# A change to a kernel

A Trainium2 kernel in raw Bass for eight cores. Each change is traced through the code before it is run; then its result is given, and at the end why.

## The inputs

From the reference program:

~~~python
kernel_name = 'mk_seq_preln_d1_jaxref_1024_ed2715'
def setup_inputs(seed: int = 0):
    np.random.seed(seed)
    _w = jnp.asarray
    def _L0_attn_setup():
        import jax, jax.numpy as jnp
        import numpy as np
        B, S, E, H = (2, 2048, 1024, 16)
        D = E // H
        key = jax.random.key(seed)
        ks = jax.random.split(key, 8)
        hidden_states = jax.random.normal(ks[0], (B, S, E), dtype=jnp.float32)
        Wq = jax.random.normal(ks[1], (E, E), dtype=jnp.float32) * 0.02
        Wk = jax.random.normal(ks[2], (E, E), dtype=jnp.float32) * 0.02
        Wv = jax.random.normal(ks[3], (E, E), dtype=jnp.float32) * 0.02
        bq = jnp.zeros((E,), jnp.float32)
        bk = jnp.zeros((E,), jnp.float32)
        bv = jnp.zeros((E,), jnp.float32)
        eye = jnp.eye(E, dtype=jnp.float32)
        Wfq = eye + jax.random.normal(ks[4], (E, E), dtype=jnp.float32) * 0.02
        Wfk = eye + jax.random.normal(ks[5], (E, E), dtype=jnp.float32) * 0.02
        bfq = jnp.zeros((E,), jnp.float32)
        bfk = jnp.zeros((E,), jnp.float32)
        return dict(hidden_states=hidden_states, Wq=Wq, bq=bq, Wk=Wk, bk=bk, Wv=Wv, bv=bv, Wfq=Wfq, bfq=bfq, Wfk=Wfk, bfk=bfk)
    _L0_attn_in = _L0_attn_setup()
    def _L0_ffn_setup():
        import jax, jax.numpy as jnp
        import numpy as np
        HIDDEN = 1024
        INNER = 4096
        def _weight_quant(w):
            scale = 1.0 / jnp.clip(jnp.mean(jnp.abs(w)), 1e-05)
            wq = jnp.clip(jnp.round(w * scale), -1.0, 1.0) / scale
            return w + jax.lax.stop_gradient(wq - w)
        def _act_quant(x):
            scale = 127.0 / jnp.clip(jnp.max(jnp.abs(x), axis=-1, keepdims=True), 1e-05)
            xq = jnp.clip(jnp.round(x * scale), -128.0, 127.0) / scale
            return x + jax.lax.stop_gradient(xq - x)
        def _bitlinear(x, w):
            return jnp.einsum('bsi,oi->bso', _act_quant(x), _weight_quant(w))
        key = jax.random.key(seed)
        k0, k1, k2, k3 = jax.random.split(key, 4)
        x = jax.random.normal(k0, (4, 2048, HIDDEN), dtype=jnp.float32)
        w_gate = jax.random.normal(k1, (INNER, HIDDEN), dtype=jnp.float32) / np.sqrt(HIDDEN)
        w_up = jax.random.normal(k2, (INNER, HIDDEN), dtype=jnp.float32) / np.sqrt(HIDDEN)
        w_down = jax.random.normal(k3, (HIDDEN, INNER), dtype=jnp.float32) / np.sqrt(INNER)
        return {'x': x, 'w_gate': w_gate, 'w_up': w_up, 'w_down': w_down}
    _L0_ffn_in = _L0_ffn_setup()
    _d = {
        "L0_attn_hidden_states": _L0_attn_in["hidden_states"],
        "L0_attn_Wq": _L0_attn_in["Wq"],
        "L0_attn_bq": _L0_attn_in["bq"],
        "L0_attn_Wk": _L0_attn_in["Wk"],
        "L0_attn_bk": _L0_attn_in["bk"],
        "L0_attn_Wv": _L0_attn_in["Wv"],
        "L0_attn_bv": _L0_attn_in["bv"],
        "L0_attn_Wfq": _L0_attn_in["Wfq"],
        "L0_attn_bfq": _L0_attn_in["bfq"],
        "L0_attn_Wfk": _L0_attn_in["Wfk"],
        "L0_attn_bfk": _L0_attn_in["bfk"],
        "L0_ffn_w_gate": _L0_ffn_in["w_gate"],
        "L0_ffn_w_up": _L0_ffn_in["w_up"],
        "L0_ffn_w_down": _L0_ffn_in["w_down"],
    }
    _x0 = _d["L0_attn_hidden_states"]
    _d["L0_attn_hidden_states"] = jax.random.normal(jax.random.fold_in(jax.random.key(seed), 1), (4, 4096, 1024), dtype=_x0.dtype)
    del _x0
    return _d
~~~

## The kernel

This version passes the check below. Parts that the changes do not touch are left out, as marked.

~~~python
import numpy as np
import ml_dtypes
import concourse.bass as bass
import concourse.mybir as mybir
from concourse.bass_utils import run_bass_kernel_spmd
from contextlib import ExitStack
F32 = mybir.dt.float32
F16 = mybir.dt.float16
BF16 = mybir.dt.bfloat16
I32 = mybir.dt.int32
F8 = mybir.dt.float8e4
AX = mybir.AxisListType.X
ALU = mybir.AluOpType
ACTF = mybir.ActivationFunctionType
bfd = ml_dtypes.bfloat16
D = 1024
CH = D // 128
DI = 4096
NPAIR = 8
PSTR = 130
EPS = 1e-5
TQ = 16
TKV = 32
NQ = TQ * 128
ROUND32 = 12582912.0
ROUND16 = 1536.0
DEFER = 5
NE = 8
NWST = 4
NWF = 3
NP1 = 10
NRET = 3
NPRE = 3
LAG = 3
NXF = 6
class Queue:
    def __init__(self, e, sems):
        self.e, self.sems, self.met, self.held, self.n = e, sems, {}, None, 0
    def wait_ge(self, name, value):
        if value <= self.met.get(name, 0):
            return
        self.met[name] = value
        if self.held:
            self.e.wait_ge(*self.held)
        self.held = (self.sems[name], value)
    def put(self, inst, done=None, by=1):
        if self.held:
            inst.wait_op(self.held[0], self.held[1], "sem-ge")
            self.held = None
        if done:
            inst.then_inc(self.sems[done], by)
        return inst
    def tick(self, inst, own):
        self.put(inst, own)
        self.n += 1
        return self.n
    def after(self, own, n):
        self.wait_ge(own, n)
SEMS = """
ids b8 bfk bfq bv dX0 dX1 dX2 dX3 dF4 dF5
dS0 dS1 dS2 dS3 dS4 dS5 dS6 dS7 dW0 dW1 dW2 dW3
dR013 dR014 dR015 dR113 dR114 dR115 dE0 dE1 dE2 dE3 dE4 dL0 dL1
dH0 dH1 dG0 dG1 dY0 dY1 dY2 dY3 dY4 dY5
XT V CK BK K KV Q CQ MN ctx AT G U down
dve memset mv XH XTe VRv CKv castv TK MK TQ MQ rz CQe BKe brep msum mean scale
deq kvsv rden cm x2 mv2 xc r2 mxr f2 sgu aqT h hmx hs hc y
act r r2a VRa CKa casta EK VE VC EQ unit kvsa aq16 silu hq
xb usc hr
""".split()
def build_nc():
    nc = bass.Bass("TRN2", target_bir_lowering=False,
                   dynamic_dma_scratch_size=1024)
    def ext(name, shape, dt=F32):
        return nc.dram_tensor(name, shape, dt, kind="ExternalInput")
    x_own, x_oth = ext("x_own", [NQ, D]), ext("x_oth", [NQ, D])
    w_in = {n: ext(n, [D, D]) for n in ("wk", "wfkT", "wvT", "wq", "wfqT")}
    bk8, bq8 = ext("bk8", [128, CH]), ext("bq8", [128, CH])
    b_in = {n: ext(n, [D]) for n in ("bfk", "bfq", "bv")}
    wg_in, wu_in = ext("wgT", [D, DI]), ext("wuT", [D, DI])
    wd_in = ext("wdT", [DI, D])
    id_b, id_h = ext("id_b", [128, 128], BF16), ext("id_h", [128, 128], F16)
    y_out = nc.dram_tensor("y", [NQ, D], F32, kind="ExternalOutput")
    s_eq = nc.dram_tensor("s_eq", [TQ * D, 128], BF16, kind="Internal")
    s_hq = nc.dram_tensor("s_hq", [2 * DI, 128], BF16, kind="Internal")
    top = [1152]
    def region(size):
        top[0] += size
        assert top[0] <= 229344, top[0]
        return top[0] - size
    def sb(name, n, dt, off):
        return nc.alloc_sbuf_tensor_at(name, [128, n], dt, offset=off)
    rSM = region(4352)
    rWG, rWU, rWC = region(32768), region(32768), region(32768)
    rWV, rXR, rLG = region(16384), region(16384), region(8192)
    rXT, rXH, rVS = region(16384), region(6144), region(4160)
    rBB, rKV, rTM = region(8192), region(2112), region(4096)
    rBV, rEL, rWS = region(4096), region(2048), region(8192 * NWST)
    rHQ = region(4096)
    rJK = rSM + 2304
    identb = sb("identb", 128, BF16, rSM)
    identh = sb("identh", 128, F16, rSM + 256)
    ones = sb("ones", 128, F32, rSM + 512)
    b8 = sb("b8", 2 * CH, F32, rSM + 1024)
    cst = sb("cst", 8, F32, rSM + 1088)
    absc = sb("absc", 48, F32, rSM + 1152)
    msum = sb("msum", 16, F32, rSM + 1344)
    bnst = sb("bnst", 4 * 12, F32, rSM + 1408)
    mv = sb("mv", 4 * 2, F32, rSM + 1600)
    rr = sb("rr", 4, F32, rSM + 1632)
    nm = sb("nm", 8, F32, rSM + 1664)
    zk = sb("zk", 2, F32, rSM + 1696)
    rz = sb("rz", 2, F32, rSM + 1728)
    ks = sb("ks", 8, F32, rSM + 1760)
    rden = sb("rden", 16, F32, rSM + 1792)
    bn2 = sb("bn2", 12, F32, rSM + 1856)
    mv2 = sb("mv2", 2, F32, rSM + 1920)
    l2 = sb("l2", 16, F32, rSM + 1952)
    hmx = sb("hmx", 8, F32, rSM + 2016)
    hsc = sb("hsc", 32, F32, rSM + 2176)
    nw = sb("nw", 2, F32, rSM + 2112)
    lnv = sb("lnv", 4, F32, rSM + 2144)
    wnat = sb("wnat", CH * D, BF16, rWG)
    wfT = sb("wfT", CH * D, BF16, rWG + 16384)
    wg8 = sb("wg8", CH * DI, F8, rWG)
    stage = sb("stage", 8 * D, F32, rWU)
    wu8 = sb("wu8", CH * DI, F8, rWU)
    wcq = sb("wcq", CH * D, BF16, rWC)
    wck = sb("wck", CH * D, BF16, rWC + 16384)
    wd8 = sb("wd8", 32 * D, F8, rWC)
    wv = sb("wv", CH * D, BF16, rWV)
    vra = sb("vra", 4 * D, F32, rWC)
    vrb = [sb(f"vrb{k}", D, F32, o) for k, o in enumerate(
        [rLG + 4096, rBV, rTM, rBB + 4096])]
    hmid = sb("hmid", DI, F32, rWV)
    xr = sb("xr", 4 * D, F32, rXR)
    lg = sb("lg", 2 * D, F32, rLG)
    hqs = sb("hqs", DI, BF16, rLG)
    xTs = [sb(f"xT{k}", D, BF16, o) for k, o in enumerate(
        [rXT, rXT + 2048, rXT + 4096, rXT + 6144, rXT + 8192, rXT + 10240,
         rHQ, rHQ + 2048])]
    eqs = [sb(f"eq{k}", D, BF16, o) for k, o in enumerate(
        [rHQ, rXT + 10240, rXT + 12288, rXT + 14336, rHQ + 2048])]
    NEQ = len(eqs)
    brep = sb("brep", 2 * CH * 128, BF16, rXT + 12288)
    silu = sb("silu", 2 * 512, F32, rXT + 8192)
    hqTa = sb("hqTa", DI, BF16, rXT)
    hqTb = sb("hqTb", DI, BF16, rBB)
    hqTc = sb("hqTc", 2 * D, BF16, rXT + 12288)
    hqTd = sb("hqTd", 2 * D, BF16, rHQ)
    xh = sb("xh", D, BF16, rXH)
    ek = sb("ek", 2 * D, BF16, rXH + 2048)
    aqT = sb("aqT", 2 * D, BF16, rXH)
    aq16 = sb("aq16", D, F16, rXH + 4096)
    vst = sb("vst", 2 * NPAIR * PSTR, BF16, rVS)
    eld = [sb("eld0", D, BF16, rEL), sb("eld1", D, BF16, rVS)]
    bkc = sb("bkc", D, F32, rBB)
    bqc = sb("bqc", D, F32, rBB + 4096)
    kvs = sb("kvs", NPAIR * PSTR, BF16, rKV)
    bvb = sb("bvb", D, F32, rBV)
    tmp = sb("tmp", D, F32, rTM)
    wst = sb("wst", NWST * 2048, F32, rWS)
    keep = [sb("keep0", 4 * 2048, F32, rWG), sb("keep1", 4 * 2048, F32, rWU)]
    junk = sb("junk", 2048, F8, rJK)
    xr2 = sb("xr2", 2 * D, F32, rWS + 8192 * (NWST - 1))
    def hqT_at(t, c):
        if t % 3 < 2:
            b = (hqTa, hqTb)[t % 3]
        else:
            b, c = (hqTc, hqTd)[c // 16], c % 16
        return b, c * 128
    def xf(t, a=0, b=D):
        s = t % NXF
        r = xr if s < 4 else xr2
        s = s % 4
        return r[:, s * D + a:s * D + b]
    def xT_of(i):
        return xTs[i if i < NE else (i - NE) % 5]
    def vraw(i):
        return vra[:, i * D:(i + 1) * D] if i < 4 else vrb[i - 4][...]
    st = ExitStack()
    ps = st.enter_context(nc.psum_tensor("ps", [128, 4096], F32))
    S = {n: st.enter_context(nc.semaphore(n)) for n in SEMS}
    AB = [ps[:, 0:1024], ps[:, 1024:2048]]
    G = [ps[:, 0:512], ps[:, 512:1024]]
    U = [ps[:, 1024:1536], ps[:, 1536:2048]]
    T = ps[:, 2048:2560]
    Tb, Th = T.bitcast(BF16), T.bitcast(F16)
    KB = [ps[:, 2560:3072], ps[:, 3072:3584], ps[:, 3584:4096]]
    def bank4(i):
        return ps[:, 1024 * i:1024 * i + 512].bitcast(BF16)
    wnat3 = wnat[...].rearrange("p (j d) -> p j d", d=D)
    def rows(name, j, dst):
        return (name, j, w_in[name].ap()[j * 128:(j + 1) * 128, :],
                lambda s: s, dst[:, j * D:(j + 1) * D])
    def block(b, h):
        return ("wk", 2 * b + h,
                w_in["wk"].ap()[h * 512:(h + 1) * 512,
                                b * 256:(b + 1) * 256]
                .rearrange("(j p) c -> p j c", p=128),
                lambda s: s.rearrange("p (j c) -> p j c", c=256),
                wnat3[:, 4 * h:4 * h + 4, b * 256:(b + 1) * 256])
    pieces = [rows("wvT", j, wv) for j in range(CH)]
    pieces += [rows("wfkT", j, wfT) for j in range(CH)]
    pieces += [block(b, h) for b in range(4) for h in range(2)]
    for j in range(CH):
        pieces += [rows("wq", j, wnat), rows("wfqT", j, wfT)]
    NC = len(pieces)
    NV = 24
    piece_no = {(c[0], c[1]): n for n, c in enumerate(pieces)}
    EARLY = (NV, NV + 1, NV + 2, NV + 4)
    def slot_of(n):
        return stage[:, (n % 8) * D:(n % 8 + 1) * D]
    def on_dve(n):
        return n >= 8 and (n % 2 == 0 if n < NV else n % 4 != 3)
    cast_at = {}
    for n in range(NC):
        k = "castv" if on_dve(n) else "casta"
        cast_at[n] = (k, 1 + sum(1 for m in range(n) if on_dve(m) == on_dve(n)))
    def cast_of(name, j):
        return cast_at[piece_no[name, j]]
    WI = [wg_in, wu_in, wd_in]
    def unit_src(w, u):
        if w < 2:
            c, h = u // 2, u % 2
            return WI[w].ap()[c * 128:(c + 1) * 128, h * 2048:(h + 1) * 2048]
        return wd_in.ap()[u * 256:(u + 1) * 256, :].rearrange(
            "(c p) i -> p c i", p=128)
    def unit_dst(w, u):
        return (wg8, wu8, wd8)[w][:, u * 2048:(u + 1) * 2048]
    kept = list(range(16 - NRET, 16))
    rest = list(range(16 - NRET))
    units = [(1, 1, u) for u in rest + kept] + [(1, 0, u) for u in rest]
    units += [(2, 1, u) for u in kept] + [(1, 0, u) for u in kept]
    own = [(2, 1, u) for u in rest] + [(2, 0, u) for u in kept + rest]
    for u in range(NP1):
        own[4 * u + 3:4 * u + 3] = [(1, 2, u)]
    units += own
    NA = len(units)
    units += [(1, 2, u) for u in range(NP1, 16)] + [(2, 2, u) for u in range(16)]
    unit_no = {k: n for n, k in enumerate(units)}
    NU = len(units)
    cq_slot = {5 + m: m for m in range(9)}
    slot_q = {i: i - TQ for i in range(TQ, TKV - DEFER)}
    late_q = list(range(TQ - DEFER, TQ))
    slot_len = [4 + (4 if i >= NE else 0) +
                (4 if i in cq_slot or TQ <= i < TKV - DEFER else 0)
                for i in range(TKV - 2)]
    slot_units = {i: [] for i in range(TKV)}
    for n in range(NPRE, NA):
        want = sum(slot_len[:4]) + (n + 1 - NPRE) * sum(slot_len[4:]) / (
            NA - NPRE)
        slot_units[next(i for i in range(TKV - 2) if sum(
            slot_len[:i + 1]) >= want - 1e-6)].append(n)
    slot_of_unit = {n: i for i, l in slot_units.items() for n in l}
    mean_at = {slot_of_unit[unit_no[1, w, 15]] + 2: w for w in range(2)}
    ffn_units = {}
    n1 = NA
    for t, at_oc in enumerate([(1, 2, 3, 4, 5, 6), (2, 3, 4, 6, 7),
                               (2, 3, 4, 5, 6, 7), (2, 3, 4, 5, 6)]):
        ffn_units[t] = {oc: n1 + k for k, oc in enumerate(at_oc)}
        n1 += len(at_oc)
    assert n1 == NU
    wslot_of, k = [], 0
    for n, (p_, w, u) in enumerate(units):
        if w < 2 and u in kept:
            wslot_of.append(None)
        else:
            if n == NA:
                k = 0
            wslot_of.append(k % (NWST if n < NA else NWF))
            k += 1
    prev_in_slot, loaded = {}, {}
    for n, s in enumerate(wslot_of):
        if s is None:
# ... lines 275 to 284 left out
    def wslot(n):
        s = wslot_of[n]
        if s is None:
            k = units[n][2] - 16 + NRET
            return keep[units[n][1]][:, k * 2048:(k + 1) * 2048]
        return wst[:, s * 2048:(s + 1) * 2048]
    def start_unit(q, n):
        p_, w, u = units[n]
        dst = wslot(n)
        if w == 2:
            dst = dst.rearrange("p (c i) -> p c i", i=D)
        if wslot_of[n] is None:
            if w == 0:
                q.wait_ge("CQ", 9)
            else:
                q.wait_ge(*cast_at[NC - 1])
                q.wait_ge(*cast_at[NC - 2])
        elif prev_in_slot[n] is not None:
            q.wait_ge("unit", prev_in_slot[n] + 1)
        q.put(q.e.dma_start(dst, unit_src(w, u)), loaded[n][0], 16)
# ... lines 305 to 320 left out
    bank_of["Q", late_q[3]], bank_of["Q", late_q[4]] = 0, 1
    def raw_done(i):
        return ("VRv", 1) if i == 2 else ("VRa", i + 1 if i < 2 else i)
    def cke_done(m):
        return ("CKv" if m % 2 == 0 else "CKa", m // 2 + 1)
    def x_done(i):
        return f"dX{i % 4}", 16 * (i // 4 + 1)
    def x2in_done(t):
        s = t % NXF
        return ((f"dX{s}", 16 * (8 + t // NXF + 1)) if s < 4 else
                (f"dF{s}", 16 * (t // NXF + 1)))
    def y_done(t):
        return f"dY{t % NXF}", 16 * (t // NXF + 1)
    def eqs_done(t):
        return f"dE{t % NEQ}", 16 * (t // NEQ + 1)
    def eld_done(t):
        return f"dL{t % 2}", 16 * (t // 2 + 1)
    def ctx_bank(t, part):
        return KB[part] if t <= LAG + 1 else (KB[0], T, KB[0])[part]
    lg1 = lg[:, D:2 * D]
    lq_at = {t: lg1 for t in range(TQ - DEFER + 1)}
    lq_at[late_q[1]] = lg[:, 0:D]
    lq_at[late_q[2]] = hmid[:, 2 * D:3 * D]
    lq_at[late_q[3]] = lg1
    lq_at[late_q[4]] = hmid[:, 3 * D:4 * D]
    def xsrc(i):
        t, src = (i, x_oth) if i < TQ else (i - TQ, x_own)
        return src.ap()[t * 128:(t + 1) * 128, :]
    def tensor(e):
        pe = Queue(e, S)
        free = [raw_done(0), raw_done(1)]
        t_free = [raw_done(2)]
        def product(key, lhs, rhs, freed):
            b = bank_of[key]
            pe.wait_ge(*free[b])
            free[b] = freed
            for h in range(2):
                for c in range(CH):
                    pe.put(e.matmul(AB[b][:, 512 * h:512 * h + 512], lhs(c),
                                    rhs[:, c * D + 512 * h:c * D + 512 * h + 512],
                                    start=(c == 0), stop=(c == CH - 1)),
                           key[0] if h == 1 and c == CH - 1 else None)
        def x_lhs(i):
            x = xT_of(i)
            return lambda c: x[:, c * 128:c * 128 + 128]
        def col_lhs(m):
            return lambda c: wnat[:, c * D + m * 128:c * D + m * 128 + 128]
        def brep_lhs(k):
            return lambda c: brep[:, k * D + c * 128:k * D + c * 128 + 128]
        def transposes(i, out):
            pe.wait_ge("XH", i + 1)
            pe.wait_ge("ids", 32)
            for c in range(CH):
                pe.put(e.transpose(out[:, c * 128:(c + 1) * 128],
                                   xh[:, c * 128:(c + 1) * 128], identb[...]),
                       "XT" if c == CH - 1 else None)
        def v4(i, j):
            pe.wait_ge("XTe", i + 1)
            pe.wait_ge(*cast_of("wvT", j))
            for h in range(2):
                pe.put(e.matmul(
                    ps[:, 1024 * i + 512 * h:1024 * i + 512 * h + 512],
                    xT_of(i)[:, j * 128:j * 128 + 128],
                    wv[:, j * D + 512 * h:j * D + 512 * h + 512],
                    start=(j == 0), stop=(j == CH - 1)),
                    "V" if h == 1 and j == CH - 1 else None)
        def xt(i):
            pe.wait_ge(*t_free[0])
            transposes(i, Tb)
            t_free[0] = ("XTe", i + 1)
        def kv(i):
            s = i % 2
            pe.wait_ge("VRv", 1)
            pe.wait_ge(*raw_done(3))
            pe.wait_ge("VC", i + 1)
            for pr in range(NPAIR):
                pe.put(e.matmul(
                    KB[pr // 3][:, PSTR * (pr % 3):PSTR * (pr % 3) + 129],
                    ek[:, s * D + pr * 128:s * D + pr * 128 + 128],
                    vst[:, s * 1040 + pr * PSTR:s * 1040 + pr * PSTR + 129],
                    start=(i == 0 and pr % 3 == 0),
                    stop=(i == TKV - 1 and pr in (2, 5, 7))),
                    "KV" if pr == NPAIR - 1 else None)
        def k_(i):
            pe.wait_ge("XTe", i + 1)
            pe.wait_ge(*cke_done(7))
            pe.wait_ge(*cke_done(6))
            product(("K", i), x_lhs(i), wck, ("TK", i + 1))
        def v_(i):
            pe.wait_ge("XTe", i + 1)
            product(("V", i), x_lhs(i), wv,
                    raw_done(i) if i < NE else ("VC", i + 1))
        def q_(t):
            pe.wait_ge("CQe", 8)
            product(("Q", t), x_lhs(TQ + t), wcq, ("TQ", t + 1))
        def mean(w):
            pe.wait_ge("msum", order_of_scale[w])
            pe.wait_ge(*t_free[0])
            pe.put(e.matmul(T[:, 0:1], ones[...], msum[:, w:w + 1], start=True,
                            stop=True), "MN")
            t_free[0] = ("mean", order_of_scale[w])
        x_in = [9.9, 12.9, 16.3, 21.1]
        w_in_at = [9.8, 11.4, 14.6, 16.2, 19.4, 21.0, 22.6, 24.2]
        order4 = [(x_in[i] - 1.4, i, -1) for i in range(4)]
        order4 += [(max(x_in[i], w_in_at[j]), i, j) for i in range(4)
                   for j in range(CH)]
        for _, i, j in sorted(order4):
            if j < 0:
                transposes(i, bank4(i))
            else:
                v4(i, j)
        xt(4)
        for i in range(4, NE):
            if i + 1 < NE:
                xt(i + 1)
            v_(i)
        for m in range(CH):
            for j in (7, 6):
                pe.wait_ge(*cast_of("wfkT", j))
            for j in (2 * (m // 2), 2 * (m // 2) + 1):
                pe.wait_ge(*cast_of("wk", j))
            product(("CK", m), col_lhs(m), wfT, cke_done(m))
        pe.wait_ge("brep", 1)
        pe.wait_ge(*free[bank_of["BK"]])
        for h in range(2):
            for c in range(CH):
                pe.put(e.matmul(AB[bank_of["BK"]][:, 512 * h:512 * h + 512],
                                brep_lhs(0)(c),
                                wfT[:, c * D + 512 * h:c * D + 512 * h + 512],
                                start=(c == 0), stop=(c == CH - 1)),
                       "BK" if h == 1 and c == CH - 1 else None)
        free[bank_of["BK"]] = ("BKe", 1)
        k_(0)
        k_(1)
        for i in range(TKV):
            if i == NE:
                kv(i - 1)
            if i >= NE:
                v_(i)
            if i in slot_q:
                q_(slot_q[i])
            if i in cq_slot:
                m = cq_slot[i]
                if m < 8:
                    pe.wait_ge(*cast_of("wq", 7))
                    pe.wait_ge(*cast_of("wfqT", 7))
                else:
                    pe.wait_ge("brep", 2)
                product(("CQ", m), col_lhs(m) if m < 8 else brep_lhs(1), wfT,
                        ("CQe", m + 1))
            if i in mean_at:
                mean(mean_at[i])
            if i == TKV - 1:
                q_(late_q[0])
            elif i:
                k_(i + 1)
            if i >= NE:
                kv(i)
            elif i:
                kv(i - 1)
            if NE <= i + 2 < TKV:
                xt(i + 2)
        q_(late_q[1])
        def ctx(t, part, bank):
            prs = range(3 * part, min(3 * part + 3, NPAIR))
            pe.wait_ge("kvsv", 1)
            pe.wait_ge("kvsa", 1)
            pe.wait_ge(*eld_done(t))
            for k, pr in enumerate(prs):
                pe.put(e.matmul(
                    bank[:, PSTR * k:PSTR * k + PSTR],
                    eld[t % 2][:, pr * 128:pr * 128 + 128],
                    kvs[:, pr * PSTR:pr * PSTR + PSTR],
                    start=(k == 0), stop=(pr in (2, 5, 7))),
                    "ctx" if pr in (2, 5, 7) else None)
        def aq_transposes(t):
            pe.wait_ge(*t_free[0])
            pe.wait_ge("aq16", t + 1)
            for c in range(CH):
                pe.put(e.transpose(Th[:, c * 128:(c + 1) * 128],
                                   aq16[:, c * 128:(c + 1) * 128], identh[...]),
                       "AT" if c == CH - 1 else None)
            t_free[0] = ("aqT", t + 1)
        def down(t, h):
            if t:
                pe.wait_ge("y", 2 * (t - 1) + h + 1)
            else:
                pe.wait_ge("cm", 3 * (LAG + 1) + 2 + h)
            for c in range(32):
                b, o = hqT_at(t, c)
                pe.wait_ge(f"dG{c // 16}", 16 * (t + 1))
                pe.wait_ge("unit", unit_no[2, 2, c // 2] + 1)
                pe.put(e.matmul(
                    KB[1 + h], b[:, o:o + 128],
                    wd8[:, c * D + 512 * h:c * D + 512 * h + 512],
                    start=(c == 0), stop=(c == 31)),
                    "down" if c == 31 else None)
        def half(t, oc, out, w8, done):
            a = aqT[:, (t % 2) * D:(t % 2 + 1) * D]
            for c in range(CH):
                pe.put(e.matmul(
                    out, a[:, c * 128:c * 128 + 128],
                    w8[:, c * DI + 512 * oc:c * DI + 512 * oc + 512],
                    start=(c == 0), stop=(c == CH - 1)),
                    done if c == CH - 1 else None)
        for p in range(3):
            ctx(0, p, KB[p])
        q_(late_q[2])
        q_(late_q[3])
        q_(late_q[4])
        aq_transposes(0)
        for t in range(TQ):
            if 0 < t <= LAG:
                pe.wait_ge("cm", 3 * t + 3)
                for k in range(3):
                    ctx(t + 1, k, KB[k])
            for oc in range(8):
                b = oc % 2
                k = 8 * t + oc
                if k < 2:
                    pe.wait_ge("TQ", late_q[3] + 1)
                else:
                    pe.wait_ge("silu", k - 1)
                pe.wait_ge("aqT", t + 1)
                pe.wait_ge("unit", last_w + 1)
                half(t, oc, G[b], wg8, "G")
                if k < 2:
                    pe.wait_ge("TQ", late_q[4] + 1)
                else:
                    pe.wait_ge("h", k - 1)
                half(t, oc, U[b], wu8, "U")
                if t == 1 and oc == 1:
                    mean(2)
                if oc == 0 and (t == 0 or LAG < t < TQ - 1):
                    pe.wait_ge("cm", 3 * t + 3)
                    ctx(t + 1, 0, KB[0])
                    if t == 0:
                        ctx(t + 1, 1, KB[1])
                        ctx(t + 1, 2, KB[2])
                    else:
                        pe.wait_ge(*t_free[0])
                        ctx(t + 1, 1, T)
                        t_free[0] = ("cm", 3 * (t + 1) + 2)
                if LAG < t < TQ - 1 and oc == 1:
                    pe.wait_ge("cm", 3 * (t + 1) + 1)
                    ctx(t + 1, 2, KB[0])
                if t + 1 < TQ and oc == 6:
                    aq_transposes(t + 1)
            if t >= LAG:
                down(t - LAG, 0)
                down(t - LAG, 1)
        for t in range(TQ - LAG, TQ):
            down(t, 0)
            down(t, 1)
    def sync(e):
        sp = Queue(e, S)
        def load(sem, out, in_):
            sp.put(e.dma_start(out, in_), sem, 16)
        def load_x(i):
            if i >= 4:
                sp.wait_ge("XH", i - 3)
            load(x_done(i)[0], xr[:, (i % 4) * D:(i % 4 + 1) * D], xsrc(i))
        def load_bias(n, dst):
            load(n, dst[...], b_in[n].ap().rearrange("(a d) -> a d", a=1)
                 .broadcast_to([128, D]))
        def load_piece(n):
            if n >= 8:
                sp.wait_ge(*cast_at[n - 8])
            load(f"dS{n % 8}", pieces[n][3](slot_of(n)), pieces[n][2])
        load("ids", identb[...], id_b.ap())
        load("ids", identh[...], id_h.ap())
        load_x(0)
        load_x(1)
        load_piece(0)
        load_piece(1)
        load_x(2)
        load_piece(2)
        load_piece(3)
        load_x(3)
        for n in range(4, 8):
            load_piece(n)
        for i in range(4, NE):
            load_x(i)
        load("b8", b8[:, 0:CH], bk8.ap())
        load("b8", b8[:, CH:2 * CH], bq8.ap())
        for n in range(8, NV):
            load_piece(n)
        load_bias("bfk", bkc)
        for n in range(4):
            start_unit(sp, n)
        for n in range(NV, NV + 8):
            load_piece(n)
        start_unit(sp, 4)
        def load_xf(t):
            if t < 4:
                sp.wait_ge("XH", TKV - 3 + t)
            elif t < NXF:
                sp.wait_ge("unit", last_x + 1)
            else:
                sp.wait_ge(*y_done(t - NXF))
            load(x2in_done(t)[0], xf(t), xsrc(TQ + t))
        for i in range(TKV):
            if i < 2:
                for n in range(NV + 8 + 4 * i, NV + 12 + 4 * i):
                    load_piece(n)
            if i == NE:
                sp.wait_ge("VE", 8)
                load_bias("bfq", bqc)
                load_bias("bv", bvb)
            if 4 <= i < TKV - 4:
                load_x(i + 4)
            elif i >= TKV - 4:
                load_xf(i + 4 - TKV)
            for n in slot_units[i]:
                if n > 4 and wslot_of[n] is not None:
                    start_unit(sp, n)
        def load_eld(t):
            if t >= 2:
                sp.wait_ge("ctx", 3 * (t - 2) + 3)
            elif t == 1:
                sp.wait_ge("KV", TKV)
            sp.wait_ge(*eqs_done(t))
            sp.put(e.dma_start(eld[t % 2][...],
                               s_eq.ap()[t * D:(t + 1) * D, :], transpose=True),
                   eld_done(t)[0], 16)
        def store_y(t):
            sp.wait_ge("y", 2 * t + 2)
            sp.put(e.dma_start(y_out.ap()[t * 128:(t + 1) * 128, :], xf(t)),
                   y_done(t)[0], 16)
        def hq_rows(t, h):
            o = (t % 2) * DI + 2048 * h
            return s_hq.ap()[o:o + 2048, :]
        def hq_out(t):
            for h in range(2):
                if t >= 2:
                    sp.wait_ge(f"dG{h}", 16 * (t - 1))
                sp.wait_ge("hq", 4 * t + 2 * h + 2)
                sp.put(e.dma_start(
                    hq_rows(t, h).rearrange("(c n) k -> n c k", n=128),
                    hqs[:, 2048 * h:2048 * h + 2048].rearrange(
                        "p (c k) -> p c k", k=128)), f"dH{h}", 16)
        def hq_back(t):
            for h in range(2):
                if t >= 3:
                    sp.wait_ge("down", 2 * (t - 3) + 2)
                sp.wait_ge("Q", TQ)
                sp.wait_ge("EQ", TQ - 1)
                for k in range(NEQ):
                    sp.wait_ge(*eqs_done(TQ - 1 - k))
                sp.wait_ge(f"dH{h}", 16 * (t + 1))
                b, o = hqT_at(t, 16 * h)
                sp.put(e.dma_start(b[:, o:o + 2048], hq_rows(t, h),
                                   transpose=True), f"dG{h}", 16)
        load_eld(0)
        for n in range(NA, NA + NWF):
            start_unit(sp, n)
        load_eld(1)
        load_xf(4)
        load_xf(5)
        for t in range(TQ):
            if t + 2 < TQ:
                load_eld(t + 2)
            if t:
                hq_out(t - 1)
                hq_back(t - 1)
            if t > LAG:
                store_y(t - 1 - LAG)
            if NXF <= t + 2 < TQ:
                load_xf(t + 2)
        hq_out(TQ - 1)
        hq_back(TQ - 1)
        for t in range(TQ - 1 - LAG, TQ):
            store_y(t)
        for t in range(TQ - NXF, TQ):
            sp.wait_ge(*y_done(t))
        sp.put(e.nop())
    def vector(e):
        v = Queue(e, S)
        def cast(n):
            name, j, _, view, out = pieces[n]
            v.wait_ge(f"dS{n % 8}", 16 * (n // 8 + 1))
            if n >= NV:
                v.wait_ge("BK", 1)
            v.put(e.tensor_copy(out, view(slot_of(n))), "castv")
        def stats(i):
            s = i % 4
            v.wait_ge(*x_done(i))
            for h in range(2):
                k = v.tick(e.bn_stats(
                    bnst[:, s * 12 + 6 * h:s * 12 + 6 * h + 6],
                    xr[:, s * D + 512 * h:s * D + 512 * h + 512]), "dve")
            v.after("dve", k)
            v.put(e.bn_aggr(mv[:, 2 * s:2 * s + 2],
                            bnst[:, s * 12:s * 12 + 12]), "mv")
        def x_hat(i):
            s = i % 4
            v.wait_ge("r", i + 1)
            if i:
                v.wait_ge("XT", i)
            v.put(e.tensor_scalar(
                xh[...], xr[:, s * D:(s + 1) * D], mv[:, 2 * s:2 * s + 1],
                rr[:, s:s + 1], op0=ALU.subtract, op1=ALU.mult), "XH")
        def xt_out(i):
            v.wait_ge("XT", i + 1)
            v.put(e.tensor_copy(xT_of(i)[...], bank4(i) if i < 4 else Tb), "XTe")
        def tk(i):
            v.wait_ge("K", i + 1)
            v.wait_ge("BKe", 1)
            if i:
                v.wait_ge("EK", i)
            v.put(e.tensor_tensor(lg[:, 0:D], AB[bank_of["K", i]], bkc[...],
                                  op=ALU.add), "TK")
            v.wait_ge("TK", i + 1)
            v.put(e.reduce_max(nm[:, i % 2:i % 2 + 1], lg[:, 0:D], axis=AX,
                               negate=True), "MK")
        def tq(t):
            v.wait_ge("Q", t + 1)
            v.wait_ge("CQe", 9)
            if 0 < t <= TQ - DEFER:
                v.wait_ge("EQ", t)
            elif t == late_q[1]:
                v.wait_ge("EK", TKV)
            elif t == late_q[3]:
                v.wait_ge("EQ", late_q[0] + 1)
            v.put(e.tensor_tensor(lq_at[t], AB[bank_of["Q", t]], bqc[...],
                                  op=ALU.add), "TQ")
        def mq(t):
            v.wait_ge("TQ", t + 1)
            if t >= 6:
                v.wait_ge("EQ", t - 5)
            v.put(e.reduce_max(nm[:, 2 + t % 6:3 + t % 6], lq_at[t], axis=AX,
                               negate=True), "MQ")
        def cke(m):
            v.wait_ge("CK", m + 1)
            v.put(e.tensor_copy(wck[:, m * D:(m + 1) * D],
                                AB[bank_of["CK", m]]), "CKv")
        def cqe(m):
            b = AB[bank_of["CQ", m]]
            v.wait_ge("CQ", m + 1)
            if m < 8:
                v.wait_ge("VE", m // 2 + 1)
                v.put(e.tensor_copy(wcq[:, m * D:(m + 1) * D], b), "CQe")
            else:
                v.wait_ge("bfq", 16)
                v.put(e.tensor_tensor(bqc[...], bqc[...], b, op=ALU.add), "CQe")
        def mean1(w):
            v.wait_ge("unit", unit_no[1, w, 15] + 1)
            v.put(e.reduce_sum(msum[:, w:w + 1], absc[:, 16 * w:16 * w + 16],
                               axis=AX), "msum")
        def mean2(w):
            v.wait_ge("MN", order_of_scale[w])
            v.put(e.tensor_scalar(
                msum[:, 12 + w:13 + w], T[:, 0:1], 1.0 / (D * DI), EPS,
                op0=ALU.mult, op1=ALU.max), "mean")
            v.wait_ge("mean", order_of_scale[w])
            v.put(e.reciprocal(msum[:, 4 + w:5 + w], msum[:, 12 + w:13 + w]),
                  "scale")
            v.put(e.tensor_scalar(
                msum[:, 8 + w:9 + w], msum[:, 12 + w:13 + w],
                1.0 / 127.0 if w < 2 else 1.0, None, op0=ALU.mult), "deq")
        v.put(e.memset(ones[...], 1.0), "memset")
        v.put(e.memset(cst[:, 0:1], EPS), "memset")
        v.put(e.memset(cst[:, 1:2], -ROUND32), "memset")
        v.put(e.memset(kvs[...], 0.0), "memset")
        stats(0)
        stats(1)
        x_hat(0)
        xt_out(0)
        x_hat(1)
        stats(2)
        xt_out(1)
        x_hat(2)
        xt_out(2)
        stats(3)
        x_hat(3)
        xt_out(3)
        stats(4)
        stats(5)
        x_hat(4)
        v.wait_ge("V", 3)
        v.put(e.tensor_copy(vraw(2), ps[:, 2048:3072]), "VRv")
        xt_out(4)
        x_hat(5)
        for i in range(5, NE):
            if i + 1 < NE:
                stats(i + 1)
            xt_out(i)
            if i + 1 < NE:
                x_hat(i + 1)
            cast(2 * i - 2)
        v.wait_ge("b8", 32)
        for k in range(2):
            v.put(e.tensor_copy(
                brep[:, k * D:(k + 1) * D].rearrange("p (c m) -> p c m", m=128),
                b8[:, k * CH:(k + 1) * CH].rearrange("p (c m) -> p c m", m=1)
                .broadcast_to([128, CH, 128])), "brep")
        for n in (14, 16, 18):
            cast(n)
        cke(0)
        cast(20)
        cke(2)
        cast(22)
        cke(4)
        cke(6)
        v.wait_ge("bfk", 16)
        v.wait_ge("BK", 1)
        v.put(e.tensor_tensor(bkc[...], bkc[...], AB[bank_of["BK"]],
                              op=ALU.add), "BKe")
        cast(NV)
        cast(NV + 1)
        tk(0)
        cast(NV + 2)
        tk(1)
        cast(NV + 4)
        for i in range(TKV):
            v.wait_ge("EK", i + 1)
            v.put(e.reciprocal(rz[:, i % 2:i % 2 + 1], zk[:, i % 2:i % 2 + 1]),
                  "rz")
            if NE <= i + 2 < TKV:
                x_hat(i + 2)
            if i < 4:
                for n in range(NV + 4 * i, NV + 4 * i + 4):
                    if n not in EARLY and on_dve(n):
                        cast(n)
            if NE <= i + 3 < TKV:
                stats(i + 3)
            if i in mean_at:
                mean1(mean_at[i])
                mean2(mean_at[i])
            if i in slot_q:
                tq(slot_q[i])
                mq(slot_q[i])
            if i in cq_slot:
                cqe(cq_slot[i])
            if 0 < i < TKV - 1:
                tk(i + 1)
            if NE <= i + 2 < TKV:
                xt_out(i + 2)
        tq(late_q[0])
        v.wait_ge("KV", TKV)
        pv = KB[0][:, 0:3 * PSTR].rearrange("p (c k) -> p c k", k=PSTR)
        kv = kvs[:, 0:3 * PSTR].rearrange("p (c k) -> p c k", k=PSTR)
        for h in range(2):
            p0 = 64 * h
            v.put(e.tensor_copy(kv[p0:p0 + 64, :, p0:p0 + 64],
                                pv[p0:p0 + 64, :, p0:p0 + 64]))
            v.put(e.tensor_copy(kv[p0:p0 + 64, :, 128 + h:129 + h],
                                pv[p0:p0 + 64, :, 128:129]),
                  "kvsv" if h else None)
        mq(late_q[0])
        tq(late_q[1])
        def ctx(t, part, bank):
            npr = 3 if part < 2 else 2
            r = rden[:, 6 * part:6 * part + 2 * npr]
            pv = bank[:, 0:npr * PSTR].rearrange("p (c k) -> p c k", k=PSTR)
            o = tmp[:, 384 * part:384 * part + npr * 128]
            x2 = xf(t, 384 * part, 384 * part + npr * 128)
            n = 3 * t + part + 1
            v.wait_ge("ctx", n)
            v.put(e.reciprocal(r.rearrange("p (c k) -> p c k", k=2),
# ... lines 881 to 928 left out
        def ln2c(t):
            s = 8 * (t % 2)
            v.wait_ge("xc", t + 1)
            k = v.tick(e.tensor_reduce(l2[:, s + 1:s + 2], tmp[...], axis=AX,
                                       op=ALU.max, apply_absolute_value=True),
                       "dve")
            v.after("dve", k)
# ... lines 936 to 954 left out
        def aqt(t):
            s = t % 2
            v.wait_ge("AT", t + 1)
            v.put(e.tensor_scalar(aqT[:, s * D:(s + 1) * D], Th, -ROUND16, None,
                                  op0=ALU.add), "aqT")
# ... lines 960 to 985 left out
        def h_(t, oc):
# ... lines 987 to 999 left out
            if oc % 2:
                v.wait_ge("h", n)
                v.put(e.tensor_reduce(
                    hmx[:, s2 + k:s2 + k + 1], hmid[:, D * k:D * k + D],
                    axis=AX, op=ALU.max, apply_absolute_value=True), "hmx")
        def h_scale(t):
            s, s2 = 8 * (t % 4), 4 * (t % 2)
            v.wait_ge("hmx", 4 * t + 4)
            k = v.tick(e.tensor_reduce(hsc[:, s:s + 1], hmx[:, s2:s2 + 4],
                                       axis=AX, op=ALU.max), "dve")
            v.after("dve", k)
            v.put(e.tensor_scalar(hsc[:, s + 1:s + 2], hsc[:, s:s + 1], EPS,
                                  1.0 / 127.0, op0=ALU.max, op1=ALU.mult), "hc")
            v.wait_ge("hc", t + 1)
            v.put(e.reciprocal(hsc[:, s + 2:s + 3], hsc[:, s + 1:s + 2]), "hs")
# ... lines 1015 to 1048 left out
        def rstd(i):
            s = i % 4
            a.wait_ge("memset", 4)
            a.wait_ge("mv", i + 1)
            k = a.tick(e.activation(lnv[:, s:s + 1], mv[:, 2 * s + 1:2 * s + 2],
                                    ACTF.Ln, bias=cst[:, 0:1], scale=1.0), "act")
            a.after("act", k)
            a.put(e.activation(rr[:, s:s + 1], lnv[:, s:s + 1], ACTF.Exp,
                               bias=0.0, scale=-0.5), "r")
        def cast(n):
            name, j, _, view, out = pieces[n]
            a.wait_ge(f"dS{n % 8}", 16 * (n // 8 + 1))
            if n >= NV:
                a.wait_ge("BK", 1)
            a.put(e.activation(out, view(slot_of(n)), ACTF.Copy, bias=0.0,
                               scale=1.0), "casta")
        def v_raw(i):
            b = (ps[:, 1024 * i:1024 * i + 1024] if i < 4 else
                 AB[bank_of["V", i]])
            a.wait_ge("V", i + 1)
            a.put(e.activation(vraw(i), b, ACTF.Copy, bias=0.0, scale=1.0),
                  "VRa")
        def cke(m):
            a.wait_ge("CK", m + 1)
            a.put(e.activation(wck[:, m * D:(m + 1) * D], AB[bank_of["CK", m]],
                               ACTF.Copy, bias=0.0, scale=1.0), "CKa")
# ... lines 1075 to 1132 left out
        def ek_(i):
            a.wait_ge("MK", i + 1)
            if i >= 2:
                a.wait_ge("KV", i - 1)
            a.put(e.activation(
                ek[:, (i % 2) * D:(i % 2 + 1) * D], lg[:, 0:D], ACTF.Exp,
                bias=nm[:, i % 2:i % 2 + 1], scale=1.0,
                accum_out=zk[:, i % 2:i % 2 + 1]), "EK")
# ... lines 1141 to 1221 left out
        def aq(t):
            s = 8 * (t % 2)
            a.wait_ge("f2", t + 1)
            if t:
                a.wait_ge("AT", t)
            a.put(e.activation(aq16[...], tmp[...], ACTF.Copy, bias=ROUND16,
                               scale=l2[:, s + 4:s + 5]), "aq16")
# ... lines 1229 to 1244 left out
        def hq_(t, g):
            if t:
                a.wait_ge(f"dH{g // 2}", 16 * t)
            else:
                a.wait_ge("EQ", TQ - 1)
            a.wait_ge("hr", 4 * t + g + 1)
            a.put(e.activation(
                hqs[:, g * D:(g + 1) * D], hmid[:, g * D:(g + 1) * D],
                ACTF.Copy, bias=-ROUND32, scale=1.0), "hq")
# ... lines 1254 to 1273 left out
        def unit(n):
            p_, w, u = units[n]
            if p_ == 1:
                return
            b = wslot(n)
            if wslot_of[n] is None:
                g.wait_ge("unit", unit_no[1, w, u] + 1)
            else:
                g.wait_ge(*loaded[n])
            g.wait_ge("scale", order_of_scale[w])
            g.put(e.tensor_scalar(b, b, msum[:, 4 + w:5 + w], ROUND32,
                                  op0=ALU.mult, op1=ALU.add), "usc")
        def x_bias(t):
            g.wait_ge("bv", 16)
            g.wait_ge(*x2in_done(t))
            g.put(e.tensor_tensor(xf(t), xf(t), bvb[...], op=ALU.add), "xb")
        def h_round(t, k):
            o = hmid[:, k * D:(k + 1) * D]
            s = 8 * (t % 4) + 2
            g.wait_ge("hs", t + 1)
            g.put(e.tensor_scalar(o, o, hsc[:, s:s + 1], ROUND32, op0=ALU.mult,
                                  op1=ALU.add), "hr")
# ... lines 1296 to 1318 left out
def _layouts(inputs):
    def f32(n):
        return np.asarray(inputs[n], np.float32)
    hs = f32("L0_attn_hidden_states")
    B, S, _ = hs.shape
# ... lines 1324 to 1349 left out
def kernel(**inputs):
    nc = build_nc()
    res = run_bass_kernel_spmd(nc, _layouts(inputs), core_ids=list(range(8)))
    B, S, E = inputs["L0_attn_hidden_states"].shape
    out = np.empty((B, S, E), np.float32)
    half = S // 2
    for c in range(2 * B):
        b, h = c // 2, c % 2
        out[b, h * half:(h + 1) * half] = res.results[c]["y"]
    return out
~~~

## The check

Each version is built for the chip and then run in the instruction-level simulator with its race detector on. The run must end, and the outputs must be finite and agree with the reference within bounds. A version can fail by a data race, a semaphore race, a deadlock, NaN or inf, wrong values, a read of memory that it has not written, or a refusal by the build. The simulator fills memory that was never written with NaN and refuses most reads of bytes that still belong to an earlier tile.

## Change 1, to the kernel above

~~~diff
--- before.py
+++ after.py
@@ -60,7 +60,7 @@
 ids b8 bfk bfq bv dX0 dX1 dX2 dX3 dF4 dF5
 dS0 dS1 dS2 dS3 dS4 dS5 dS6 dS7 dW0 dW1 dW2 dW3
 dR013 dR014 dR015 dR113 dR114 dR115 dE0 dE1 dE2 dE3 dE4 dL0 dL1
-dH0 dH1 dG0 dG1 dY0 dY1 dY2 dY3 dY4 dY5
+dH0 dH1 dG00 dG01 dG02 dG10 dG11 dG12 dY0 dY1 dY2 dY3 dY4 dY5
 XT V CK BK K KV Q CQ MN ctx AT G U down
 dve memset mv XH XTe VRv CKv castv TK MK TQ MQ rz CQe BKe brep msum mean scale
 deq kvsv rden cm x2 mv2 xc r2 mxr f2 sgu aqT h hmx hs hc y
@@ -81,7 +81,7 @@
     id_b, id_h = ext("id_b", [128, 128], BF16), ext("id_h", [128, 128], F16)
     y_out = nc.dram_tensor("y", [NQ, D], F32, kind="ExternalOutput")
     s_eq = nc.dram_tensor("s_eq", [TQ * D, 128], BF16, kind="Internal")
-    s_hq = nc.dram_tensor("s_hq", [2 * DI, 128], BF16, kind="Internal")
+    s_hq = nc.dram_tensor("s_hq", [TQ * DI, 128], BF16, kind="Internal")
     top = [1152]
     def region(size):
         top[0] += size
@@ -508,7 +508,7 @@
                 pe.wait_ge("cm", 3 * (LAG + 1) + 2 + h)
             for c in range(32):
                 b, o = hqT_at(t, c)
-                pe.wait_ge(f"dG{c // 16}", 16 * (t + 1))
+                pe.wait_ge(f"dG{c // 16}{t % 3}", 16 * (t // 3 + 1))
                 pe.wait_ge("unit", unit_no[2, 2, c // 2] + 1)
                 pe.put(e.matmul(
                     KB[1 + h], b[:, o:o + 128],
@@ -648,12 +648,10 @@
             sp.put(e.dma_start(y_out.ap()[t * 128:(t + 1) * 128, :], xf(t)),
                    y_done(t)[0], 16)
         def hq_rows(t, h):
-            o = (t % 2) * DI + 2048 * h
+            o = t * DI + 2048 * h
             return s_hq.ap()[o:o + 2048, :]
         def hq_out(t):
             for h in range(2):
-                if t >= 2:
-                    sp.wait_ge(f"dG{h}", 16 * (t - 1))
                 sp.wait_ge("hq", 4 * t + 2 * h + 2)
                 sp.put(e.dma_start(
                     hq_rows(t, h).rearrange("(c n) k -> n c k", n=128),
@@ -670,7 +668,7 @@
                 sp.wait_ge(f"dH{h}", 16 * (t + 1))
                 b, o = hqT_at(t, 16 * h)
                 sp.put(e.dma_start(b[:, o:o + 2048], hq_rows(t, h),
-                                   transpose=True), f"dG{h}", 16)
+                                   transpose=True), f"dG{h}{t % 3}", 16)
         load_eld(0)
         for n in range(NA, NA + NWF):
             start_unit(sp, n)
@@ -682,11 +680,17 @@
                 load_eld(t + 2)
             if t:
                 hq_out(t - 1)
-                hq_back(t - 1)
+            if t == 3:
+                hq_back(0)
+            if t == 4:
+                hq_back(1)
+            if t >= 4:
+                hq_back(t - 2)
             if t > LAG:
                 store_y(t - 1 - LAG)
             if NXF <= t + 2 < TQ:
                 load_xf(t + 2)
+        hq_back(TQ - 2)
         hq_out(TQ - 1)
         hq_back(TQ - 1)
         for t in range(TQ - 1 - LAG, TQ):
~~~

### Trace

1. The diff, hunk by hunk.
 - SEMS: `dG0 dG1` becomes `dG00 dG01 dG02 dG10 dG11 dG12`.
 - `s_hq` in DRAM grows from `2 * DI` to `TQ * DI` rows of 128 bf16.
 - PE `down`: the wait becomes `f"dG{c // 16}{t % 3}"` at `16 * (t // 3 + 1)`.
 - `hq_rows`: the offset is `t * DI + 2048 * h`. `hq_out` loses its wait on `dG{h}`.
 - `hq_back`: the increment goes to `f"dG{h}{t % 3}"`.
 - SP's loop: `hq_back(0)` moves to t=3, `hq_back(1)` and `hq_back(2)` to t=4, then `hq_back(t - 2)`. `hq_back(TQ - 2)` comes after the loop, ahead of `hq_out(TQ - 1)`.

2. Names and budget. With h in 0..1 and t % 3 in 0..2, the f-string gives exactly the six listed names. `c // 16` for c in 0..31 gives 0 or 1, so PE forms the same six. Counting SEMS by rows gives 11+12+13+14+14+19+17+15+3 = 118. The Trainium skill's overview gives 256 semaphores per core, of which some are reserved, and four more fit. No printed line still uses `dG0` or `dG1`.

3. Is every tile brought back once and in ascending order? SP t=1 and t=2: only hq_out(0) and hq_out(1). t=3: hq_out(2), hq_back(0). t=4: hq_out(3), hq_back(1), hq_back(2). t=5: hq_out(4), hq_back(3). t=9: hq_out(8), hq_back(7). t=15: hq_out(14), hq_back(13). After the loop: hq_back(14), hq_out(15), hq_back(15). All of 0..15 appear once, each after its own hq_out.

4. Do values match between increment and wait? Tile 0 raises dG00 and dG10 to 16, tile 3 to 32, tile 15 to 96. `down(15)` waits for 16*(15//3+1) = 96, and `down(7)` waits on dG01 for 16*3 = 48, raised by tiles 1, 4 and 7. They agree.

5. Can two DMAs in flight share one of these semaphores? The Trainium skill's DMA page warns that early increments of a later DMA may then fill the count. hq_back(1) and hq_back(2) are issued back to back, but they use dG01 and dG02. Sharing starts at distance three. hq_back(3) has `sp.wait_ge("down", 2 * (t - 3) + 2)` = 2, and PE's `down(0)` waited for dG00≥16 and dG10≥16 before its matmuls. So tile 0's increments are complete before tile 3 is issued; at tile 15 the wait is down≥26, that is down(12). Ordered throughout.

6. What did the removed wait protect? The old `o = (t % 2) * DI` let hq_out(t) overwrite rows that hq_back(t-2) was reading. Now tile t owns rows 4096t..4096t+4095. The last one ends at 15*4096+2048+2048 = 65536 = TQ*DI, in bounds. No DRAM row is written twice, so the write-after-read hazard is gone. SBUF `hqs` is still guarded on ACT by `a.wait_ge(f"dH{g // 2}", 16 * t)`.

7. Does each transpose read rows already written? `sp.wait_ge(f"dH{h}", 16 * (t + 1))` remains. For dH0, hq_out(1) waits for hq≥6, whose ACT writes waited for dH0≥16, so successive increments are ordered. At t=4, hq_back(1) may find dH0 already past 32; that value still contains tile 1's increments in full.

8. The destinations: tiles 0, 3, 6.. use hqTa, tiles 1, 4, 7.. use hqTb, tiles 2, 5, 8.. use hqTc and hqTd. Reuse has distance three, guarded by the down wait. For the first uses, hqTb covers bkc and bqc, and hqTc and hqTd cover eqs slots. `Q` at 16, `EQ` at 15 and the five `eqs_done` waits all stay inside `hq_back`, and the first issue now comes later. Does any other SP instruction lean on those waits having been met at t=1? `load_eld` waits on its own `eqs_done(t)` and `ctx`, `load_xf` on `y_done`, `hq_out` on `hq`. None needs them.

9. Deadlock, first trips. `down(0)` is at the end of PE trip 3 and needs hq_back(0), now behind hq_out(2) and load_eld(5). load_eld(5) needs ctx≥12, that is ctx(3), from PE trip 2. hq_out(2) needs the FFN halves of PE trip 2. PE reaches `down(0)` only after `pe.wait_ge("h", k - 1)` for k=31, that is h through tile 3, oc 5. Vector's y(0) therefore already has to follow that point. Tile 3's h reuses `hmid` slices that tile 2's rounding and hq must consume, though the deciding part of `h_` and the vector loop is left out. The printed chain hs, hr, hq has no wait on y or down.

10. At SP t=4, hq_out(3) precedes hq_back(1), which `down(1)` needs at the end of PE trip 4. PE trip 3 has emitted all G and U of tile 3 before down(0), and down(0)'s transpose was issued at t=3. store_y(0) comes after hq_back(2), which has no down wait. load_xf(6) follows store_y(0), its `y_done(0)` source. No cycle appears.

11. Steady state. `down(t-3)` in PE trip t needs hq_back(t-3), issued in SP trip t-1. SP trip t's hq_back(t-2) waits for down(t-5), from PE trip t-2. SP trip 13: store_y(9) needs down(9) from PE trip 12, whose transpose was issued in SP trip 11. At the tail, hq_back(14) waits for down(11) and hq_back(15) for down(12), both before any unissued tile. PE's down(13), down(14) and down(15) then follow, and only after them come store_y(12) to store_y(15).

12. Transpose streams: `load_eld` and `hq_back` both issue on SP, so they form one stream. The Trainium skill's corruption warning concerns two streams; no new one is made. Shapes and SBUF operands of the DMAs are unchanged.

13. Weighing. The removed dG wait is covered by the private DRAM rows. The riskiest new access is the back-to-back pair hq_back(1) and hq_back(2), closed by the per-`t % 3` semaphores together with `sp.wait_ge("down", 2 * (t - 3) + 2)`. The remaining doubt lies in the left-out vector, ACT and GpSimd loop order. The forecast is that the version passes.

Verdict before the run: it passes the check (chance of passing: 92 in 100).

### Result

The version passed the check. It also gave the right result on a Trainium2 chip.

## Why change 1 passed

A near version failed with a semaphore race:

~~~text
SemaphoreRace: SP (I-8218) increments semaphore 138:dG0 from 16 to 32 and is not ordered after PE (I-2857)'s wait for it >= 16, which can be met by SP (I-8213) (incremented it to 16) and also by this update: on hardware the wait may pass after either.
~~~

From that version to this one:

~~~diff
--- before.py
+++ after.py
@@ -61,5 +61,5 @@
 dS0 dS1 dS2 dS3 dS4 dS5 dS6 dS7 dW0 dW1 dW2 dW3
 dR013 dR014 dR015 dR113 dR114 dR115 dE0 dE1 dE2 dE3 dE4 dL0 dL1
-dH0 dH1 dG0 dG1 dY0 dY1 dY2 dY3 dY4 dY5
+dH0 dH1 dG00 dG01 dG02 dG10 dG11 dG12 dY0 dY1 dY2 dY3 dY4 dY5
 XT V CK BK K KV Q CQ MN ctx AT G U down
 dve memset mv XH XTe VRv CKv castv TK MK TQ MQ rz CQe BKe brep msum mean scale
@@ -509,5 +509,5 @@
             for c in range(32):
                 b, o = hqT_at(t, c)
-                pe.wait_ge(f"dG{c // 16}", 16 * (t + 1))
+                pe.wait_ge(f"dG{c // 16}{t % 3}", 16 * (t // 3 + 1))
                 pe.wait_ge("unit", unit_no[2, 2, c // 2] + 1)
                 pe.put(e.matmul(
@@ -669,5 +669,5 @@
                 b, o = hqT_at(t, 16 * h)
                 sp.put(e.dma_start(b[:, o:o + 2048], hq_rows(t, h),
-                                   transpose=True), f"dG{h}", 16)
+                                   transpose=True), f"dG{h}{t % 3}", 16)
         load_eld(0)
         for n in range(NA, NA + NWF):
~~~

The easiest place to break was the completion count on the transposes back from `s_hq`. `hq_out` no longer waits on `dG{h}`, and `hq_back(1)` and `hq_back(2)` now issue together, with nothing making SP first see an earlier transpose land.

The near version differs only in the semaphore names, PE's wait and the `hq_back` increment. Its message says the step of `dG0` from 16 to 32 is not ordered after PE's wait for 16. By the printed order of the increments that step is `hq_back(1)`, the step to 16 is `hq_back(0)`, and the wait is in `down(0)`. PE could then have read `hqTa` before it was filled.

Here `f"dG{h}{t % 3}"` gives neighbouring tiles different semaphores. A semaphore's next user is three tiles on, behind `sp.wait_ge("down", 2 * (t - 3) + 2)`. That count follows the matmuls that waited for the earlier increment. The rule comes from the message, and the Trainium skill's DMA page agrees: two DMAs in flight on one semaphore can fill each other's count.

In the kernel before the change `hq_out`'s dG wait ordered tiles two apart. For tiles 0 and 1, `hq_back(1)` waited on `hq_out(1)`, issued after `hq_back(0)`; whether that protected the pair, no message says.

The removed wait also guarded DRAM rows; `o = t * DI + 2048 * h` writes each row once.

The trace in hindsight. The forecast was right. Step 5 decided it: distance-three sharing, closed by the down wait; step 6 closed the removed DRAM guard. Step 11 is false where it says "only after them come store_y(12) to store_y(15)". `store_y(12)` waits for y at 26, which needs down(12) only; the second half of `down(13)` itself waits for that same 26. The deadlock argument survives. Step 13 names `hq_back(1)` and `hq_back(2)` as riskiest; the message concerns tiles 0 and 1, which the same lines close. Step 9 rested partly on the left-out `h_` and vector loop; the result settles that no deadlock occurred, and the chip gave right values.

To carry over. When a wait is removed and DMAs that count on one semaphore are moved, check that each next increment is ordered after the consumer's wait for the earlier one, here through a wait on that consumer's completion, or after the earlier increment itself.
